# Easy-row phase: per-row records loaded once into a resident SBUF buffer instead of streamed per tile

A Trainium2 kernel in raw Bass, reviewed for correctness before it was run.

## The reference

~~~python
import numpy as np
import jax
import jax.numpy as jnp
def _softmax(x, axis=-1):
    return jax.nn.softmax(x, axis=axis)
def _gelu(x):
    return jax.nn.gelu(x, approximate=True)
def _silu(x):
    return jax.nn.silu(x)
def _sigmoid(x):
    return jax.nn.sigmoid(x)
def _layernorm(x, axis=-1, eps=1e-5):
    m = jnp.mean(x, axis=axis, keepdims=True)
    v = jnp.var(x, axis=axis, keepdims=True)
    return (x - m) / jnp.sqrt(v + eps)
def _scatter_add(tgt, idx, src, axis=0):
    return tgt.at[idx].add(src)
def _segment_sum(src, seg, n):
    return jax.ops.segment_sum(src, seg, n)
kernel_name = 'mk_adj_resnorm_d1_adj_1024_871dae'
def setup_inputs(seed: int = 0):
    np.random.seed(seed)
    _w = jnp.asarray
    def _rec_inputs():
        import jax
        import jax.numpy as jnp
        _gk = jax.random.key(seed)
        x = -0.0002928 + 1 * jax.random.normal(jax.random.fold_in(_gk, 1), (4096, 1024), jnp.float32)
        _a = jax.random.bernoulli(jax.random.fold_in(_gk, 2), 0.00195312, (4096, 4096))
        _af = _a.astype(jnp.float32)
        adj = _af
        return x, adj
    x, adj = _rec_inputs()
    def _L0_gnn_setup():
        import jax, jax.numpy as jnp
        import numpy as np
        N = 4096
        D_IN = 1024
        H = 16
        DH = D_IN // H
        ALPHA = 0.2
        MASK_VAL = -65500.0
        key = jax.random.key(seed)
        ks = jax.random.split(key, 7)
        x = jax.random.normal(ks[0], (N, D_IN), dtype=jnp.float32)
        adj = jax.random.randint(ks[1], (N, N), 0, 2).astype(jnp.float32)
        s = 1.0 / np.sqrt(D_IN)
        W_seq = jax.random.normal(ks[2], (D_IN, D_IN), dtype=jnp.float32) * s
        a1 = jax.random.normal(ks[3], (DH,), dtype=jnp.float32) / np.sqrt(DH)
        a2 = jax.random.normal(ks[4], (DH,), dtype=jnp.float32) / np.sqrt(DH)
        W_out = jax.random.normal(ks[5], (D_IN, D_IN), dtype=jnp.float32) * s
        b_out = jax.random.normal(ks[6], (D_IN,), dtype=jnp.float32) * 0.01
        return {'x': x, 'adj': adj, 'W_seq': W_seq, 'a1': a1, 'a2': a2, 'W_out': W_out, 'b_out': b_out}
    _L0_gnn_all = _L0_gnn_setup()
    _L0_gnn_in = {k: v for k, v in _L0_gnn_all.items() if k in ('W_seq', 'a1', 'a2', 'W_out', 'b_out', )}
    del _L0_gnn_all
    return {
        "x": x,
        "adj": adj,
        "L0_gnn_W_seq": _L0_gnn_in["W_seq"],
        "L0_gnn_a1": _L0_gnn_in["a1"],
        "L0_gnn_a2": _L0_gnn_in["a2"],
        "L0_gnn_W_out": _L0_gnn_in["W_out"],
        "L0_gnn_b_out": _L0_gnn_in["b_out"],
    }
def reference(x, adj, L0_gnn_W_seq, L0_gnn_a1, L0_gnn_a2, L0_gnn_W_out, L0_gnn_b_out):
    import jax
    import jax.numpy as jnp
    def _L0_gnn_ref(x, adj, W_seq, a1, a2, W_out, b_out):
        import jax, jax.numpy as jnp
        import numpy as np
        N = 4096
        D_IN = 1024
        H = 16
        DH = D_IN // H
        ALPHA = 0.2
        MASK_VAL = -65500.0
        seq = (x @ W_seq).reshape(N, H, DH)
        score1 = jnp.einsum('nhd,d->hn', seq, a1)
        score2 = jnp.einsum('nhd,d->hn', seq, a2)
        scores = score1[:, :, None] + score2[:, None, :]
        scores = jax.nn.leaky_relu(scores, negative_slope=ALPHA)
        scores = scores + (1.0 - adj)[None, :, :] * MASK_VAL
        attn = jax.nn.softmax(scores, axis=-1)
        hidden = jnp.einsum('hij,jhd->ihd', attn, seq).reshape(N, D_IN)
        hidden = hidden @ W_out + b_out
        return jax.nn.elu(hidden)
    x = _layernorm(x + _L0_gnn_ref(x, adj, L0_gnn_W_seq, L0_gnn_a1, L0_gnn_a2, L0_gnn_W_out, L0_gnn_b_out), axis=-1)
    return x
_drawn_inputs = setup_inputs
def setup_inputs(seed=0):
    import zlib
    import numpy as np
    out = dict(_drawn_inputs(seed))
    spreads = {}
    factors = {'L0_gnn_b_out': 6.668}
    for name, (base, spread) in spreads.items():
        noise = np.random.default_rng([zlib.crc32(name.encode()), seed]).standard_normal(out[name].shape)
        drawn = base * np.exp(spread * noise) if base else spread * noise
        out[name] = jnp.asarray(drawn.astype(out[name].dtype))
    for name, factor in factors.items():
        out[name] = (out[name] * factor).astype(out[name].dtype)
    return out
~~~

## The kernel before

This version passed the check below.

Parts that the change does not touch are left out, as marked.

~~~python
from contextlib import ExitStack
import concourse.bass as bass
from concourse import mybir
ALU = mybir.AluOpType
ACT = mybir.ActivationFunctionType
AX = mybir.AxisListType
F32 = mybir.dt.float32
BF16 = mybir.dt.bfloat16
F16 = mybir.dt.float16
U32 = mybir.dt.uint32
I32 = mybir.dt.int32
P = 128
HEADS = 16
ALPHA = 0.2
EPS = 1e-5
QUARTERS = 4
SLOTS = 24
HARD = SLOTS + 1
GROUP = 4
UNIT = 16
W_LIFT = 1024.0
H_LIFT = 64.0
NOWHERE = 1.0e6
R_IDX, R_VALID, R_A, R_C, R_SELF, R_LONE, R_ALL = 0, SLOTS, 2 * SLOTS, 2 * SLOTS + HEADS, 2 * SLOTS + 2 * HEADS, 2 * SLOTS + 2 * HEADS + 1, 96
def gat_layer(nc, x, adj, w_seq, a1, a2, w_out, b_out, out):
    N, D = x.shape
    NT = N // P
    KT = D // P
    SEQ = D + 2 * HEADS
    ROW = D + HEADS
    seq_d = nc.dram_tensor("seq_scratch", (N, SEQ), F32).ap()
    rec_d = nc.dram_tensor("record_scratch", (N, R_ALL), F32).ap()
    hid_d = nc.dram_tensor("hidden_scratch", (N, ROW), F32).ap()
    outer = ExitStack()
    with outer:
        def keep(name, shape, dt):
            return outer.enter_context(nc.sbuf_tensor(name, shape, dt))
# ... lines 38 to 45 left out
        with nc.sbuf_tensor("near", [P, GROUP, SEQ], F32) as near:
# ... lines 47 to 50 left out
def project_and_search(nc, x, adj, w_seq, a1, a2, seq_d, identf, identb, ones, slots, degree, N, D, NT, KT, SEQ):
    DH = D // HEADS
    SC = SEQ // 3
    QN = N // QUARTERS
    with ExitStack() as ctx:
        def sb(name, shape, dt):
            return ctx.enter_context(nc.sbuf_tensor(name, shape, dt))
        def ps(name, shape, dt):
            return ctx.enter_context(nc.psum_tensor(name, shape, dt))
        def sem(name):
            return ctx.enter_context(nc.semaphore(name))
# ... lines 62 to 103 left out
        def _(pool):
# ... lines 105 to 112 left out
            for k in range(KT):
# ... lines 114 to 116 left out
                pool.tensor_tensor(wa_tmp[:, 1, :, :], w[:, k, 0:D].rearrange("p (h d) -> p h d", h=HEADS),
                                   avec[:, 1:2, :].broadcast_to([P, HEADS, DH]), ALU.mult).then_inc(a1_mul, 1)
            pool.iota(numbered[:, 0, :].bitcast(I32), pattern=[[1, N]], base=1, channel_multiplier=0).then_inc(number_made, 1)
            pool.wait_ge(number_made, 1)
            pool.tensor_copy(number[:, :], numbered[:, 0, :].bitcast(I32)).then_inc(number_made, 1)
            pool.wait_ge(number_made, 2)
            def enumerate_columns(t, tt, par, first):
                pool.wait_ge(adj_arrived[par], 16 * (tt + 1))
                if not first:
                    pool.wait_ge(searched, t - 1)
                pool.tensor_tensor(numbered[:, par, :], adj_in[:, par, :], number[:, :], ALU.mult).then_inc(is_numbered, 1)
            enumerate_columns(0, 0, 0, True)
            enumerate_columns(1, 0, 1, True)
# ... lines 130 to 133 left out
        def _(sp):
            sp.dma_start(avec[:, 0, :], a2.partition_broadcast(P)).then_inc(a_in, 16)
            sp.dma_start(avec[:, 1, :], a1.partition_broadcast(P)).then_inc(a_in, 16)
            def loads(t, par, first):
                if not first:
                    sp.wait_ge(x_turned, t - 1)
                sp.dma_start(xin[:, par, :], x[bass.ds(t * P, P), :]).then_inc(x_in[par], 16)
                if not first:
                    sp.wait_ge(is_numbered, t - 1)
                    sp.wait_ge(summed, t - 1)
                sp.dma_start(adj_in[:, par, :], adj[bass.ds(t * P, P), :]).then_inc(adj_arrived[par], 16)
            for k in range(KT):
                sp.dma_start(w[:, k, 0:D], w_seq[k * P:(k + 1) * P, :]).then_inc(w_in[k], 16)
# ... lines 147 to 193 left out
        def _(dve):
            def weights(k):
# ... lines 196 to 198 left out
                dve.tensor_tensor(wa_tmp[:, 0, :, :], w[:, k, 0:D].rearrange("p (h d) -> p h d", h=HEADS),
                                  avec[:, 0:1, :].broadcast_to([P, HEADS, DH]), ALU.mult).then_inc(a2_mul, 1)
                dve.wait_ge(a1_mul, k + 1)
                dve.wait_ge(a2_mul, k + 1)
# ... lines 203 to 206 left out
                dve.scalar_tensor_tensor(w_lo[:, k, :], w[:, k, :], W_LIFT, w_hi[:, k, :],
                                         ALU.mult, ALU.subtract).then_inc(w_split, 1)
            def copy_xT(t, par, first):
                if not first:
# ... lines 211 to 215 left out
            def search(t, tt, par):
# ... lines 217 to 229 left out
                dve.wait_ge(summed, t + 1)
                dve.tensor_copy(degree[:, bass.ds(t, 1)], row_sum[:, par:par + 1]).then_inc(kept, 1)
                dve.drain()
            dve.wait_ge(a_in, 32)
# ... lines 234 to 250 left out
        def _(act):
# ... lines 252 to 264 left out
            def evacuate(t, tt, par, first):
                act.wait_ge(seq_done, t + 1)
                if not first:
                    act.wait_ge(seq_out[par], 16 * tt)
                act.activation(seq[:, par, :].rearrange("p (c s) -> p c s", c=3), seq_ps[:, par, :, 0:SC], ACT.Copy,
                               scale=1.0 / W_LIFT).then_inc(seq_copied, 1)
                act.wait_ge(seq_copied, t + 1)
                act.dma_start(seq_d[bass.ds(t * P, P), :], seq[:, par, :]).then_inc(seq_out[par], 16)
            for k in range(KT):
                act.wait_ge(wa_sum, 2 * (k + 1))
# ... lines 275 to 297 left out
def sort_rows(nc, seq_d, rec_d, identf, ones, slots, degree, powers, ctrl, near, N, D, NT, SEQ):
    KEYS = HARD
    KC = KEYS * NT
    HC = KC // 2
    UNITS = N // UNIT
    with ExitStack() as ctx:
        def sb(name, shape, dt):
            return ctx.enter_context(nc.sbuf_tensor(name, shape, dt))
        def ps(name, shape, dt):
            return ctx.enter_context(nc.psum_tensor(name, shape, dt))
        def sem(name):
            return ctx.enter_context(nc.semaphore(name))
# ... lines 310 to 316 left out
        expo = sb("expo", [P, NT, 2, HEADS], F32)
        record = sb("record", [P, NT, R_ALL], F32)
        self_i = sb("self_i", [P, NT], I32)
        keys_i = sb("keys_i", [P, KEYS], I32)
# ... lines 321 to 336 left out
        rank = sb("rank", [P, NT], F32)
        rank_u = sb("rank_u", [P, NT], U32)
        clipped = sb("clipped", [1, NT], F32)
        groups = sb("groups", [1, 2, NT], F32)
# ... lines 341 to 362 left out
        def _(pool):
# ... lines 364 to 367 left out
            pool.memset(all_b[:, :], 1.0).then_inc(consts, 1)
            pool.memset(record[:, :, R_LONE:R_ALL], 0.0).then_inc(consts, 1)
            pool.wait_ge(consts, 6)
            pool.affine_select(out=before[:, :], in_=all_b[:, :], compare_op=ALU.is_gt, fill=0.0,
# ... lines 372 to 374 left out
            for t in range(NT):
                pool.indirect_dma_start(rec_d, bass.IndirectOffsetOnAxis(ap=rank_u[:, t:t + 1], axis=0),
                                        record[:, t, :], None, bounds_check=N - 1).then_inc(scattered, 16)
            pool.wait_ge(scattered, 16 * NT)
# ... lines 379 to 385 left out
        def _(dve):
# ... lines 387 to 395 left out
            dve.wait_ge(consts, 7)
            done(dve.tensor_scalar(record[:, :, R_VALID:R_A], slots[:, :, :], 0.0, None, ALU.is_gt))
            done(dve.tensor_scalar(empty[:, :, :], slots[:, :, :], 0.0, NOWHERE, ALU.is_equal, ALU.mult))
            done(dve.tensor_copy(keys[:, :], keys_i[:, :]))
            done(dve.tensor_copy(last[:, :], last_i[:, :]))
            done(dve.tensor_copy(units[:, :], units_i[:, :]))
            dve.wait_ge(step, n)
            done(dve.tensor_reduce(captured[:, :], record[:, :, R_VALID:R_A], AX.X, ALU.add))
            done(dve.scalar_tensor_tensor(record[:, :, R_IDX:R_VALID].bitcast(U32), slots[:, :, :], -1.0,
                                          empty[:, :, :], ALU.add, ALU.add))
            dve.wait_ge(step, n)
            done(dve.tensor_tensor(complete[:, :], captured[:, :], degree[:, :], ALU.is_equal))
            dve.wait_ge(step, n)
            done(dve.scalar_tensor_tensor(easy[:, :], degree[:, :], 0.0, complete[:, :], ALU.is_gt, ALU.mult))
            dve.wait_ge(step, n)
            done(dve.scalar_tensor_tensor(key[:, :], degree[:, :], -float(HARD), easy[:, :], ALU.add, ALU.mult))
            dve.wait_ge(step, n)
            done(dve.tensor_scalar(keys[:, :], keys[:, :], -float(HARD), None, ALU.add))
            dve.wait_ge(step, n)
            done(dve.tensor_tensor(hot[:, :, :], key[:, None, :].broadcast_to([P, KEYS, NT]),
                                   keys[:, :, None].broadcast_to([P, KEYS, NT]), ALU.is_equal), "hot")
            done(dve.tensor_copy(record[:, :, R_SELF].bitcast(U32), self_i[:, :]))
            done(dve.tensor_scalar(record[:, :, R_LONE], degree[:, :], 0.0, None, ALU.is_equal))
            dve.wait_ge(scores_in, 16)
# ... lines 420 to 422 left out
            dve.wait_ge(step, n)
            done(dve.tensor_scalar(diag_max[:, :], identf[0:HEADS, 0:HEADS], head_max[:, 0:1], None, ALU.mult), "diag_max")
            dve.wait_ge(max_spread, 1)
            done(dve.tensor_copy(max_s2[:, :], max_ps[:, :]))
# ... lines 427 to 430 left out
            dve.wait_ge(step, n)
            done(dve.tensor_scalar(expo[:, :, 0, :], bound[:, :, :], 0.0, 1.0 - ALPHA, ALU.min, ALU.mult))
            done(dve.tensor_scalar(expo[:, :, 1, :], bound[:, :, :], 0.0, ALPHA - 1.0, ALU.max, ALU.mult), "expo")
            dve.wait_ge(counted, 1)
            done(dve.tensor_copy(total[:, :].rearrange("p (b c) -> p b c", b=2), tot_ps[:, :, 0:HC]))
# ... lines 436 to 449 left out
            dve.wait_ge(step, n)
            done(dve.tensor_tensor(place[:, :, :], total[:, :].rearrange("p (k t) -> p k t", k=KEYS), hot[:, :, :], ALU.mult))
            dve.wait_ge(step, n)
            done(dve.tensor_reduce(rank[:, :], place[:, :, :].rearrange("p k t -> p t k"), AX.X, ALU.add))
# ... lines 454 to 456 left out
            hard0 = row0[:, (HARD - 1) * NT:(HARD - 1) * NT + 1]
            done(dve.tensor_scalar(n_hard[:, :], hard0, -1.0, float(N), ALU.mult, ALU.add))
            done(dve.tensor_scalar(clipped[:, :], hard0.broadcast_to([1, NT]), -1.0, None, ALU.add))
            dve.wait_ge(step, n)
            done(dve.tensor_tensor(clipped[:, :], clipped[:, :], last[:, :], ALU.min))
            done(dve.tensor_scalar(groups[:, 0, :], last[:, :], 0.0, None, ALU.mult))
            g = 0
            for k in range(0, SLOTS, GROUP):
                dve.wait_ge(step, n)
                done(dve.scalar_tensor_tensor(groups[:, 1 - g, :], clipped[:, :], row0[:, k * NT:k * NT + 1],
# ... lines 467 to 473 left out
            cur, d = 0, 1
            while d < NT:
                dve.wait_ge(step, n)
                done(dve.tensor_tensor(starts[:, 1 - cur, d:NT], starts[:, cur, d:NT], starts[:, cur, 0:NT - d], ALU.add))
                done(dve.tensor_copy(starts[:, 1 - cur, 0:d], starts[:, cur, 0:d]))
                cur, d = 1 - cur, 2 * d
            dve.wait_ge(step, n)
            done(dve.tensor_copy(ctrl[:, 0:NT], groups[:, g, :]))
            done(dve.tensor_tensor(ctrl[:, NT:2 * NT], starts[:, cur, :], groups[:, g, :], ALU.subtract))
            done(dve.tensor_scalar(unit_on[:, :], units[:, :], n_hard[:, 0:1], None, ALU.is_lt))
            dve.wait_ge(step, n)
            done(dve.tensor_reduce(n_units[:, :], unit_on[:, :], AX.X, ALU.add))
            dve.wait_ge(step, n)
            done(dve.tensor_scalar(ctrl[:, 2 * NT:2 * NT + 1], n_units[:, :], 1.0, None, ALU.max))
            done(dve.memset(near[:, :, :], 0.0))
        @block.tensor
        def _(pe):
            pe.wait_ge(step, marks["hot"])
            for b in range(2):
                flat = hot[:, :, :].rearrange("p k t -> p (k t)")[:, b * HC:(b + 1) * HC]
                pe.matmul(pre_ps[:, b, 0:HC], before[:, :], flat, start=True, stop=True)
                mm = pe.matmul(tot_ps[:, b, 0:HC], all_b[:, :], flat, start=True, stop=True)
            mm.then_inc(counted, 1)
            pe.wait_ge(step, marks["part_max"])
            pe.transpose(small_ps[0:HEADS, :], part_max[:, :], identf[:, :]).then_inc(max_turned, 1)
            pe.wait_ge(step, marks["diag_max"])
            pe.matmul(max_ps[:, :], ones[0:HEADS, :], diag_max[:, :], start=True, stop=True).then_inc(max_spread, 1)
        @block.scalar
        def _(act):
            act.wait_ge(step, marks["shifted"])
            act.activation(powers[:, :, 0, :], shifted[:, :, :], ACT.Exp).then_inc(exp_done, 1)
            act.activation(powers[:, :, 1, :], shifted[:, :, :], ACT.Exp, scale=ALPHA).then_inc(exp_done, 1)
            act.wait_ge(step, marks["expo"])
            act.activation(record[:, :, R_A:R_SELF].rearrange("p t (s h) -> p t s h", s=2), expo[:, :, :, :],
                           ACT.Exp).then_inc(exp_done, 1)
def easy_rows(nc, seq_d, rec_d, hid_d, identf, identb, ctrl, near, N, D, NT, SEQ, ROW):
    DH = D // HEADS
    MOST = SLOTS // GROUP
    DVE_HEADS = 3 * HEADS // 4
    DVE_D = DVE_HEADS * DH
    with ExitStack() as ctx:
        def sb(name, shape, dt):
            return ctx.enter_context(nc.sbuf_tensor(name, shape, dt))
        def sem(name):
            return ctx.enter_context(nc.semaphore(name))
        rec = sb("rec", [P, 2, R_ALL], F32)
        index = sb("index", [P, GROUP], U32)
        both = sb("both", [P, GROUP, 2, HEADS], F32)
        weight = sb("slot_weight", [P, GROUP, HEADS], F32)
        prod = sb("prod", [P, GROUP, D], F32)
        wsum = sb("wsum", [P, 2, HEADS], F32)
        wsum_all = sb("wsum_all", [P, NT, HEADS], F32)
        sumsT = sb("sumsT", [P, 2, D // P, P], F32)
        zero = sb("zero", [P, 512], BF16)
        sums = sb("sums", [P, 2, ROW], F32)
        accT = ctx.enter_context(nc.psum_tensor("accT", [P, 2, D // P, P], F32))
        back_ps = ctx.enter_context(nc.psum_tensor("back_ps", [P, 2, D // P, P], F32))
        rec_in = [sem("rec_in0"), sem("rec_in1")]
        index_ready = sem("index_ready")
        near_in = [sem(f"near_in{s}") for s in range(GROUP)]
        near_done = sem("near_done")
        act_done = sem("act_done")
        both_ready = sem("both_ready")
        weight_ready = sem("weight_ready")
        wsum_ready = sem("wsum_ready")
        wsum_final = sem("wsum_final")
        wsum_copied = sem("wsum_copied")
        prod_free = sem("prod_free")
        zero_made = sem("zero_made")
        carried = sem("carried")
        acc_done = sem("acc_done")
        acc_copied = sem("acc_copied")
        turned_back = sem("turned_back")
        sums_copied = sem("sums_copied")
        sums_out = [sem("sums_out0"), sem("sums_out1")]
        block = ctx.enter_context(nc.Block())
        def tiles(eng, tile):
            tile(0, 0, 0, True)
            tile(1, 0, 1, True)
            with eng.Fori(1, NT // 2) as tt:
                tile(2 * tt, tt, 0, False)
                tile(2 * tt + 1, tt, 1, False)
        def extent(eng, t):
            return (eng.value_load(ctrl[0:1, bass.ds(t, 1)], min_val=1, max_val=MOST),
                    eng.value_load(ctrl[0:1, bass.ds(t + NT, 1)], min_val=0, max_val=MOST * NT))
        @block.sync
        def _(sp):
            def tile(t, tt, par, first):
                if not first:
                    sp.wait_ge(acc_copied, t - 1)
                sp.dma_start(rec[:, par, :], rec_d[bass.ds(t * P, P), :]).then_inc(rec_in[par], 16)
            tiles(sp, tile)
        @block.gpsimd
        def _(pool):
            def tile(t, tt, par, first):
                count, start = extent(pool, t)
                pool.wait_ge(rec_in[par], 16 * (tt + 1))
                pool.sem_inc(carried, 1)
                with pool.Fori(0, count) as u:
                    for s in range(GROUP):
                        n = (start + u) * GROUP + s
                        pool.wait_ge(near_done, n + 1)
                        pool.wait_ge(act_done, n + 1)
                        pool.tensor_copy(index[:, s:s + 1], rec[:, par, bass.ds(u * GROUP + (R_IDX + s), 1)].bitcast(U32)
                                         ).then_inc(index_ready, 1)
                        pool.wait_ge(index_ready, n + 1)
                        pool.sem_inc(carried, 1)
                        pool.indirect_dma_start(near[:, s, :], None, seq_d,
                                                bass.IndirectOffsetOnAxis(ap=index[:, s:s + 1], axis=0),
                                                bounds_check=N - 1, oob_is_err=False).then_inc(near_in[s], 16)
            tiles(pool, tile)
        @block.vector
        def _(dve):
            dve.memset(zero[:, :], 0.0).then_inc(zero_made, 1)
            for s in range(GROUP):
                dve.memset(weight[:, s, :], 0.0).then_inc(near_done, 1)
                dve.memset(both[:, s, :, :], 0.0).then_inc(act_done, 1)
                dve.memset(prod[:, s, 0:1], 0.0).then_inc(prod_free, 1)
            dve.wait_ge(near_done, GROUP)
            dve.wait_ge(act_done, GROUP)
            dve.wait_ge(prod_free, GROUP)
            def tile(t, tt, par, first):
                count, start = extent(dve, t)
                dve.memset(wsum[:, par, :], 0.0).then_inc(wsum_ready, 1)
                dve.wait_ge(rec_in[par], 16 * (tt + 1))
                dve.sem_inc(carried, 1)
                with dve.Fori(0, count) as u:
                    for s in range(GROUP):
                        n = (start + u) * GROUP + s
                        dve.wait_ge(near_in[s], (start + u + 1) * 16)
                        dve.scalar_tensor_tensor(both[:, s, :, :].rearrange("p a h -> p (a h)"), near[:, s, D:SEQ],
                                                 rec[:, par, bass.ds(u * GROUP + (R_VALID + s), 1)],
                                                 rec[:, par, R_A:R_SELF], ALU.mult, ALU.mult).then_inc(both_ready, 1)
                        dve.wait_ge(both_ready, n + 1)
                        dve.wait_ge(act_done, n + 1)
                        dve.tensor_tensor(weight[:, s, :], both[:, s, 0, :], both[:, s, 1, :], ALU.max).then_inc(weight_ready, 1)
                        dve.wait_ge(prod_free, n + 1)
                        dve.wait_ge(weight_ready, n + 1)
                        dve.tensor_tensor(prod[:, s, 0:DVE_D].rearrange("p (h d) -> p h d", h=DVE_HEADS),
                                          near[:, s, 0:DVE_D].rearrange("p (h d) -> p h d", h=DVE_HEADS),
                                          weight[:, s, 0:DVE_HEADS].rearrange("p (h o) -> p h o", o=1
                                                                              ).broadcast_to([P, DVE_HEADS, DH]),
                                          ALU.mult).then_inc(near_done, 1)
                        dve.wait_ge(wsum_ready, n + 1 + t)
                        dve.tensor_tensor(wsum[:, par, :], wsum[:, par, :], weight[:, s, :], ALU.add).then_inc(wsum_ready, 1)
                dve.wait_ge(wsum_ready, (start + count) * GROUP + t + 1)
                dve.tensor_copy(wsum_all[:, bass.ds(t, 1), :], wsum[:, par:par + 1, :]).then_inc(wsum_final, 1)
            tiles(dve, tile)
        @block.tensor
        def _(pe):
            pe.wait_ge(zero_made, 1)
            def tile(t, tt, par, first):
                count, start = extent(pe, t)
                if not first:
                    pe.wait_ge(acc_copied, t - 1)
                for c in range(2):
                    pe.matmul(accT[:, par, 4 * c:4 * (c + 1), :], identb[:, :], zero[:, :],
                              start=True, stop=False, skip_group_check=True)
                with pe.Fori(0, count) as u:
                    for s in range(GROUP):
                        n = (start + u) * GROUP + s
                        pe.wait_ge(near_done, n + 1 + GROUP)
                        pe.wait_ge(act_done, n + 1 + GROUP)
                        for c in range(D // P):
                            mm = pe.matmul(accT[:, par, c, :], prod[:, s, c * P:(c + 1) * P], identf[:, :],
                                           start=False, stop=False, is_transpose=True, skip_group_check=True)
                        mm.then_inc(prod_free, 1)
                pe.matmul(accT[:, par, 0, 0:HEADS], identb[:, :], zero[:, 0:HEADS], start=False, stop=True,
                          skip_group_check=True).then_inc(acc_done, 1)
            def turn_back(t, par, first):
                pe.wait_ge(acc_copied, t + 1)
                if not first:
                    pe.wait_ge(sums_copied, t - 1)
                for c in range(D // P):
                    mm = pe.transpose(back_ps[:, par, c, :], sumsT[:, par, c, :], identf[:, :])
                mm.then_inc(turned_back, 1)
            tile(0, 0, 0, True)
            tile(1, 0, 1, True)
# ... lines 652 to 663 left out
        def _(act):
            def columns(t, par, first):
                act.wait_ge(acc_done, t + 1)
                if not first:
                    act.wait_ge(turned_back, t - 1)
                act.copy(sumsT[:, par, :, :], accT[:, par, :, :]).then_inc(acc_copied, 1)
            def rows(t, tt, par, first):
                if not first:
                    act.wait_ge(sums_out[par], 16 * tt)
                act.wait_ge(wsum_final, t + 1)
                act.copy(sums[:, par:par + 1, D:ROW], wsum_all[:, bass.ds(t, 1), :]).then_inc(wsum_copied, 1)
                act.wait_ge(turned_back, t + 1)
                act.copy(sums[:, par, 0:D], back_ps[:, par, :, :].rearrange("p c i -> p (c i)")).then_inc(sums_copied, 1)
                act.wait_ge(sums_copied, t + 1)
                act.wait_ge(wsum_copied, t + 1)
                act.dma_start(hid_d[bass.ds(t * P, P), :], sums[:, par, :]).then_inc(sums_out[par], 16)
            def products(t):
                count, start = extent(act, t)
                with act.Fori(0, count) as u:
                    for s in range(GROUP):
                        n = (start + u) * GROUP + s
                        act.wait_ge(weight_ready, n + 1)
                        act.wait_ge(prod_free, n + 1)
# ... lines 687 to 711 left out
def hard_rows(nc, adj, seq_d, rec_d, hid_d, identf, ones, powers, ctrl, N, D, NT, ROW):
    DH = D // HEADS
    QUAD = 4
    PAIRS = HEADS // 2
    PIECES = P // UNIT
    PT = NT // PIECES
    QUAD_P = 32
    LOADS = HEADS // QUAD
    with ExitStack() as ctx:
        def sb(name, shape, dt):
            return ctx.enter_context(nc.sbuf_tensor(name, shape, dt))
        def ps(name, shape, dt):
            return ctx.enter_context(nc.psum_tensor(name, shape, dt))
        def sem(name):
            return ctx.enter_context(nc.semaphore(name))
        urec = sb("urec", [UNIT, R_ALL], F32)
        piece_i = sb("piece_i", [P, 2], I32)
        piece = sb("piece", [P, 1], F32)
        of_row = sb("of_row", [P, 2], F32)
        piece_at = sb("piece_at", [P, 1], U32)
        uadj = sb("uadj", [P, PT * P], F32)
        uadjT = sb("uadjT", [P, NT, UNIT], F32)
# ... lines 734 to 764 left out
        unit_out = sem("unit_out")
        carried = sem("carried_u")
        block = ctx.enter_context(nc.Block())
        seq_v = seq_d.rearrange("(t p) c -> p t c", p=P)
# ... lines 769 to 774 left out
        def _(sp):
            count = number(sp)
            with sp.Fori(0, count) as d:
                sp.dma_start(of_row[:, :], rec_d[bass.ds(first_row(d), UNIT), R_SELF:R_SELF + 2].rearrange("i (o c) -> i o c", o=1
                             ).broadcast_to([UNIT, PIECES, 2])).then_inc(of_row_in, 16)
                sp.dma_start(urec[:, :], rec_d[bass.ds(first_row(d), UNIT), :]).then_inc(urec_in, 16)
                for q in range(LOADS):
                    if q >= 2:
                        sp.wait_ge(pair_done, d * PAIRS + (2 * (q - 1) + 2))
                        sp.sem_inc(carried, 1)
                    sp.dma_start(values[:, q % 2, :, :], seq_v[:, :, q * QUAD * DH:(q + 1) * QUAD * DH]
                                 ).then_inc(values_in[q % 2], 16)
                sp.wait_ge(unit_copied, d + 1)
                sp.sem_inc(carried, 1)
                sp.dma_start(hid_d[bass.ds(first_row(d), UNIT), :], uhid[:, :]).then_inc(unit_out, 16)
                sp.wait_ge(unit_out, (d + 1) * 16)
                sp.sem_inc(carried, 1)
        @block.gpsimd
        def _(pool):
            count = number(pool)
            pool.iota(piece_i[:, :], pattern=[[0, 2]], base=0, channel_multiplier=1).then_inc(piece_made, 1)
            pool.sem_inc(pair_done, 2)
            pool.sem_inc(pair_copied, 2)
            with pool.Fori(0, count) as d:
                pool.wait_ge(piece_ready, d + 1)
                pool.sem_inc(carried, 1)
                pool.indirect_dma_start(uadj[:, :], None, adj_pieces,
                                        bass.IndirectOffsetOnAxis(ap=piece_at[:, 0:1], axis=0),
                                        bounds_check=N * PIECES - 1).then_inc(uadj_in, 16)
        @block.vector
        def _(dve):
# ... lines 806 to 812 left out
            with dve.Fori(0, count) as d:
                dve.wait_ge(of_row_in, (d + 1) * 16)
                dve.scalar_tensor_tensor(piece_at[:, :], of_row[:, 0:1].bitcast(U32), float(PIECES), piece[:, :],
                                         ALU.mult, ALU.add).then_inc(piece_ready, 1)
                dve.wait_ge(urec_in, (d + 1) * 16)
                for s, col in enumerate((R_A, R_C)):
                    dve.tensor_tensor(diag[:, s, :, :],
                                      urec[:, col:col + HEADS].rearrange("p (h o) -> p h o", o=1).broadcast_to([UNIT, HEADS, UNIT]),
                                      identf[0:UNIT, 0:UNIT].rearrange("p (o i) -> p o i", o=1).broadcast_to([UNIT, HEADS, UNIT]),
                                      ALU.mult).then_inc(diag_ready, 1)
                dve.wait_ge(uadj_in, (d + 1) * 16)
                dve.tensor_scalar(uadj[:, :], uadj[:, :], of_row[:, 1:2], None, ALU.max).then_inc(lone_fixed, 1)
# ... lines 825 to 829 left out
                dve.wait_ge(copied, d * 2 + 2)
                dve.sem_inc(carried, 1)
                with dve.Fori(0, PAIRS // 2) as pp:
                    for b in range(2):
                        pair = 2 * pp + b
                        n = d * (3 * PAIRS) + pair * 3
                        for part, s in ((pos, 0), (neg, 1)):
                            dve.tensor_tensor(part[:, :, :, :],
                                              factor[:, s:s + 1, bass.ds(2 * pair, 2), :].broadcast_to([P, NT, 2, UNIT]),
                                              powers[:, :, s, bass.ds(2 * pair, 2)].rearrange("p t (h o) -> p t h o", o=1
                                                                                              ).broadcast_to([P, NT, 2, UNIT]),
                                              ALU.mult).then_inc(part_ready, 1)
                        dve.wait_ge(part_ready, n + 2)
                        dve.tensor_tensor(pos[:, :, :, :], pos[:, :, :, :], neg[:, :, :, :], ALU.max).then_inc(part_ready, 1)
                        dve.wait_ge(pair_done, d * PAIRS + (pair + 1))
                        dve.wait_ge(part_ready, n + 3)
                        dve.tensor_tensor(weight[:, b, :, :, 0:UNIT], pos[:, :, :, :],
                                          uadjT[:, :, :].rearrange("p t (o i) -> p t o i", o=1).broadcast_to([P, NT, 2, UNIT]),
                                          ALU.mult).then_inc(weight_ready, 1)
                        dve.wait_ge(weight_ready, d * PAIRS + (pair + 1))
                        dve.tensor_reduce(part_sum[:, bass.ds(2 * pair, 2), :],
                                          weight[:, b, :, :, 0:UNIT].rearrange("p t h i -> p h i t"), AX.X, ALU.add
                                          ).then_inc(sum_ready, 1)
# ... lines 853 to 898 left out
def output_layer(nc, x, w_out, b_out, rec_d, hid_d, out, identf, N, D, NT, KT, ROW):
    DH = D // HEADS
    CH = D // 512
    with ExitStack() as ctx:
        def sb(name, shape, dt):
            return ctx.enter_context(nc.sbuf_tensor(name, shape, dt))
        def sem(name):
            return ctx.enter_context(nc.semaphore(name))
# ... lines 907 to 929 left out
        hT_ps = ctx.enter_context(nc.psum_tensor("hT_ps", [P, KT, P], F32))
        z_ps = ctx.enter_context(nc.psum_tensor("z_ps", [P, 2, CH, 512], F32))
# ... lines 932 to 962 left out
        def _(sp):
            sp.dma_start(bias[:, :], b_out.partition_broadcast(P)).then_inc(b_in, 16)
            sp.dma_start(own[:, :, :], rec_d[:, R_SELF:R_ALL].bitcast(U32).rearrange("(t p) c -> p t c", p=P)).then_inc(own_in, 16)
            def load(t, par, first):
                if not first:
                    sp.wait_ge(normalised, t - 1)
                sp.dma_start(hid[:, par, :], hid_d[bass.ds(t * P, P), :]).then_inc(hid_in[par], 16)
            load(0, 0, True)
            load(1, 1, True)
# ... lines 972 to 1014 left out
        def _(dve):
            def normalise(t, tt, par, first):
# ... lines 1017 to 1021 left out
                dve.tensor_tensor(normed[:, par, :].rearrange("p (h d) -> p h d", h=HEADS),
                                  hid[:, par, 0:D].rearrange("p (h d) -> p h d", h=HEADS),
                                  recip[:, par, :].rearrange("p (h o) -> p h o", o=1).broadcast_to([P, HEADS, DH]),
                                  ALU.mult).then_inc(normalised, 1)
            def copy_hT(t, par, first):
                if not first:
                    dve.wait_ge(z_done, t - 1)
                dve.wait_ge(hT_high, t + 1)
                dve.scalar_tensor_tensor(hT_lo[:, par, :, :], hT_ps[:, :, :], H_LIFT, hT_hi[:, par, :, :],
                                         ALU.mult, ALU.subtract).then_inc(hT_copied, 1)
            def finish(t, tt, par, first):
                dve.wait_ge(rstd_ready, t + 1)
                if not first:
                    dve.wait_ge(out_stored[par], 16 * tt)
                dve.tensor_scalar(fin[:, par, :], y[:, par, :], mv[:, par, 0:1], rstd[:, par:par + 1],
                                  ALU.subtract, ALU.mult).then_inc(fin_ready, 1)
            def tile(t, tt, par, first, very_first, left):
                if left >= 1:
# ... lines 1040 to 1043 left out
                dve.scalar_tensor_tensor(z[:, par, :].rearrange("p (c f) -> p c f", c=CH), z_ps[:, par, :, :],
                                         1.0 / (W_LIFT * H_LIFT), bias[:, :].rearrange("p (c f) -> p c f", c=CH),
                                         ALU.mult, ALU.add).then_inc(z_ready, 1)
                dve.wait_ge(z_ready, t + 1)
                dve.tensor_scalar(neg[:, par, :], z[:, par, :], 0.0, None, ALU.min).then_inc(neg_ready, 1)
# ... lines 1049 to 1068 left out
            for k in range(KT):
                dve.wait_ge(w_high, k + 1)
                dve.scalar_tensor_tensor(w_lo[:, k, :], w[:, k, :], W_LIFT, w_hi[:, k, :],
                                         ALU.mult, ALU.subtract).then_inc(w_split, 1)
            tile(0, 0, 0, True, True, 2)
            tile(1, 0, 1, True, False, 2)
# ... lines 1075 to 1111 left out
        def _(pool):
            pool.memset(half[:, 0:1], -0.5).then_inc(const_made, 1)
            pool.wait_ge(const_made, 1)
            def gather(t, par, first):
                if not first:
                    pool.wait_ge(pos_ready, t - 1)
                pool.tensor_copy(own_t[:, par:par + 1], own[:, bass.ds(t, 1), 0]).then_inc(own_ready, 1)
                pool.wait_ge(own_ready, t + 1)
                pool.sem_inc(carried, 1)
# ... lines 1121 to 1128 left out
            def scatter(t, tt, par, first):
                if not first:
                    pool.wait_ge(out_stored[par], 16 * tt)
                pool.tensor_copy(own_s[:, par:par + 1], own[:, bass.ds(t, 1), 0]).then_inc(own_s_ready, 1)
                pool.wait_ge(fin_ready, t + 1)
                pool.wait_ge(own_s_ready, t + 1)
# ... lines 1135 to 1165 left out
_INS = ["x", "adj", "L0_gnn_W_seq", "L0_gnn_a1", "L0_gnn_a2", "L0_gnn_W_out", "L0_gnn_b_out"]
def kernel(**inputs):
# ... lines 1168 to 1172 left out
    for name in _INS:
        a = np.ascontiguousarray(inputs[name])
        arrays[f"in_{name}_dram"] = a
        args.append(nc.dram_tensor(f"in_{name}_dram", a.shape, mybir.dt.from_np(a.dtype), kind="ExternalInput").ap())
    shape = inputs["x"].shape
    args.append(nc.dram_tensor("out_0_dram", shape, F32, kind="ExternalOutput").ap())
# ... lines 1179 to 1182 left out
~~~

## The change

The easy-row phase read a 96-word record for each row tile through a two-slot buffer, and each reload waited for an older tile to leave the accumulator. This version keeps all 32 tiles of records in SBUF as `rec[P, NT * R_ALL]`. It fills them with two DMAs, one for tile 0 so that work can start early and one for tiles 1 to 31. GpSimd and VectorE then index the flat buffer by tile, and they wait on the record semaphores only in the first two tiles. This removes a small DMA and its wait from every trip of the tile loop.

~~~diff
--- before.py
+++ after.py
@@ -515,9 +515,9 @@
         def sb(name, shape, dt):
             return ctx.enter_context(nc.sbuf_tensor(name, shape, dt))
         def sem(name):
             return ctx.enter_context(nc.semaphore(name))
-        rec = sb("rec", [P, 2, R_ALL], F32)
+        rec = sb("rec", [P, NT * R_ALL], F32)
         index = sb("index", [P, GROUP], U32)
         both = sb("both", [P, GROUP, 2, HEADS], F32)
         weight = sb("slot_weight", [P, GROUP, HEADS], F32)
         prod = sb("prod", [P, GROUP, D], F32)
@@ -557,25 +557,24 @@
             return (eng.value_load(ctrl[0:1, bass.ds(t, 1)], min_val=1, max_val=MOST),
                     eng.value_load(ctrl[0:1, bass.ds(t + NT, 1)], min_val=0, max_val=MOST * NT))
         @block.sync
         def _(sp):
-            def tile(t, tt, par, first):
-                if not first:
-                    sp.wait_ge(acc_copied, t - 1)
-                sp.dma_start(rec[:, par, :], rec_d[bass.ds(t * P, P), :]).then_inc(rec_in[par], 16)
-            tiles(sp, tile)
+            sp.dma_start(rec[:, 0:R_ALL], rec_d[0:P, :]).then_inc(rec_in[0], 16)
+            sp.dma_start(rec[:, R_ALL:NT * R_ALL].rearrange("p (t r) -> p t r", r=R_ALL),
+                         rec_d[P:N, :].rearrange("(t p) r -> p t r", p=P)).then_inc(rec_in[1], 16)
         @block.gpsimd
         def _(pool):
             def tile(t, tt, par, first):
                 count, start = extent(pool, t)
-                pool.wait_ge(rec_in[par], 16 * (tt + 1))
-                pool.sem_inc(carried, 1)
+                if first:
+                    pool.wait_ge(rec_in[par], 16)
+                    pool.sem_inc(carried, 1)
                 with pool.Fori(0, count) as u:
                     for s in range(GROUP):
                         n = (start + u) * GROUP + s
                         pool.wait_ge(near_done, n + 1)
                         pool.wait_ge(act_done, n + 1)
-                        pool.tensor_copy(index[:, s:s + 1], rec[:, par, bass.ds(u * GROUP + (R_IDX + s), 1)].bitcast(U32)
+                        pool.tensor_copy(index[:, s:s + 1], rec[:, bass.ds(t * R_ALL + u * GROUP + (R_IDX + s), 1)].bitcast(U32)
                                          ).then_inc(index_ready, 1)
                         pool.wait_ge(index_ready, n + 1)
                         pool.sem_inc(carried, 1)
                         pool.indirect_dma_start(near[:, s, :], None, seq_d,
@@ -594,17 +593,18 @@
             dve.wait_ge(prod_free, GROUP)
             def tile(t, tt, par, first):
                 count, start = extent(dve, t)
                 dve.memset(wsum[:, par, :], 0.0).then_inc(wsum_ready, 1)
-                dve.wait_ge(rec_in[par], 16 * (tt + 1))
-                dve.sem_inc(carried, 1)
+                if first:
+                    dve.wait_ge(rec_in[par], 16)
+                    dve.sem_inc(carried, 1)
                 with dve.Fori(0, count) as u:
                     for s in range(GROUP):
                         n = (start + u) * GROUP + s
                         dve.wait_ge(near_in[s], (start + u + 1) * 16)
                         dve.scalar_tensor_tensor(both[:, s, :, :].rearrange("p a h -> p (a h)"), near[:, s, D:SEQ],
-                                                 rec[:, par, bass.ds(u * GROUP + (R_VALID + s), 1)],
-                                                 rec[:, par, R_A:R_SELF], ALU.mult, ALU.mult).then_inc(both_ready, 1)
+                                                 rec[:, bass.ds(t * R_ALL + u * GROUP + (R_VALID + s), 1)],
+                                                 rec[:, bass.ds(t * R_ALL + R_A, 2 * HEADS)], ALU.mult, ALU.mult).then_inc(both_ready, 1)
                         dve.wait_ge(both_ready, n + 1)
                         dve.wait_ge(act_done, n + 1)
                         dve.tensor_tensor(weight[:, s, :], both[:, s, 0, :], both[:, s, 1, :], ALU.max).then_inc(weight_ready, 1)
                         dve.wait_ge(prod_free, n + 1)
~~~

## The check

The check is the build for the chip, then a run in the instruction-level simulator with its race detector on. The run must end, and the outputs must be finite and agree with the reference within bounds. The ways it can end:

A. it passes
B. a data race: two accesses to the same memory (SBUF, PSUM or DRAM) that nothing orders, a PSUM bank conflict among them
C. a semaphore race: a wait that different increments can meet, or an increment or clear that is not ordered with a wait and can change what the wait sees
D. deadlock or hang: instructions wait on each other for ever, whether the build finds the cycle, the simulator stops, or the run times out
E. NaN or inf turns up in an output or on the way
F. wrong values: finite, but they differ from the reference by more than the check allows
G. a read of memory that was never written or still holds another tile's data, or an access out of bounds
H. the build refuses the kernel: no space, an operand or instruction that the hardware rules do not allow, or a check of the builder such as low-precision accumulation
I. the chip stops the program with an error

## The review, before the run

**Layout.** The second DMA writes `rec[:, R_ALL:NT * R_ALL]` viewed as [128, 31, 96]. Its source is `rec_d[P:N, :].rearrange("(t p) r -> p t r", p=P)`, where 3968 / 128 = 31. So `rec[p, t*96 + c]` holds `rec_d[t*128 + p, c]`, which is what both readers assume. Partitions come from dim 0 on the SBUF side and the last dim is a contiguous 384 bytes. That gives 8 × 31 = 248 data descriptors per engine, far below the 65,535 limit in the Trainium skill's "DMA: Bandwidth & Descriptors".

**Indices.** `R_A` is 48 and `2 * HEADS` is 32, so the new slice covers 48..79, the old `R_A:R_SELF`. The largest scalar index is 31·96 + 5·4 + 24 + 3 = 3023, and the largest slice end is 31·96 + 80 = 3056. Both are below 3072. If the builder bounds `u` loosely, the limit is unchanged, because the last tile has the same 96-word window as before.

**Order of record writes and reads.**
- Tile 0 has `first` true and `par` 0, so it waits `rec_in[0]` ≥ 16 and reads only columns 0..95. The second DMA may still be writing, but only from column 96 up.
- Tile 1 has `first` true and `par` 1, so it waits `rec_in[1]` ≥ 16.
- Tiles 2 to 31 follow tile 1 in program order on both GpSimd and VectorE, so they inherit that wait.
- Each semaphore receives exactly one increment of 16, and no later wait asks for 32.
- Nothing rewrites `rec`, so dropping `sp.wait_ge(acc_copied, t - 1)` leaves no write-after-read hazard.
- A detector that widened dynamic slices to the whole row would object in tile 0. The same widening would already flag `wsum_all[:, bass.ds(t, 1), :]`, written by VectorE while ScalarE reads another tile.

**Source.** All scatters into `rec_d` finish in the previous phase under `pool.wait_ge(scattered, 16 * NT)`. The old loads of tiles 0 and 1 relied on that same boundary.

**Lost throttle.** The old reload kept VectorE and GpSimd from entering tile t before tile t-2 was copied out. Each buffer was checked without it:
- `near[:, s]` and `index[:, s]`: GpSimd still waits `near_done` and `act_done` ≥ n+1, which cover slot n-4 on both consumers.
- `both[:, s]`: `near_in[s]` follows those waits, so the older read is done.
- `weight[:, s]`: `act_done` ≥ n+1 covers ScalarE; earlier `near_done` and `wsum_ready` waits cover VectorE's reads.
- `prod[:, s]`: `prod_free` ≥ n+1 is kept, so VectorE stays within four slots of TensorE.
- `accT`: TensorE has its own `pe.wait_ge(acc_copied, t - 1)`.
- `wsum[:, par]`: only VectorE touches it. Its memset came before the removed wait, so that wait never ordered it against the copy two tiles earlier. With t+1 memsets and n adds, the wait on n+1+t is exact.
- `wsum_all`: each tile has its own slot, so running ahead overwrites nothing.

**Deadlock.** Waits were only removed or made easier, and the two loads depend on nothing in this phase. No new cycle can form.

**Phase end.** Both DMAs are awaited by GpSimd and VectorE before the block ends, so none is in flight when the buffer is released.

**Space.** `rec` grows from 768 to 12,288 bytes per partition. With `near` and `prod` near 16 KiB each and `sumsT` and `sums` near 8 KiB each, the phase stays well under the roughly 208 KiB usable in the Trainium skill's "SBUF — State Buffer".

**Numerics.** The arithmetic and its order are unchanged, and index words still move as raw bits.

**Least trusted place.** `scalar_tensor_tensor` now has a register-held offset on both its pointer scalar and its second tensor. The scalar was already dynamic, and the hard-row `tensor_tensor` already takes two dynamic inputs (`factor` and `powers`). Sums of loop values already occur in `n`. Register pressure rises by about one value per tile.

Chances: A 93%, B 2%, C 1%, D 0.5%, E 0.5%, F 0.5%, G 0.5%, H 1.5%, I 0.5%.

Forecast: A

## The result

The version passed the check.

## Which parts matter

Each of these was run through the same check:

- the change without its part at lines 561 to 565 (from `def tile(t, tt, par, first):`) of the kernel before: was refused by the build ("IndexError: too many indices for AP: access pattern is 2-dimensional, but 3 were indexed /   line 559, in easy_rows: @block.sync /   line 565, in _: tiles(sp, tile)")
- the change without its part at lines 570 to 571 (from `pool.wait_ge(rec_in[par], 16 * (tt + 1))`) of the kernel before: deadlocked ("DeadlockException: Deadlock detected! / simulate(): machine quiescent with 5 timeline(s) still parked — deadlock: /   core 0 I-1609: parked on SemWait { wait: SyncWait { sync_type: semaphore, id: 142, ant_name: Some("rec_in0"), wait_mode: sem_ge_reg, wait_value: None, wait_reg: Some("Pool_tmp_1606") }, receive_overhead_ns: 8 }")
- the change without its part at lines 598 to 599 (from `dve.wait_ge(rec_in[par], 16 * (tt + 1))`) of the kernel before: deadlocked ("DeadlockException: Deadlock detected! / simulate(): machine quiescent with 5 timeline(s) still parked — deadlock: /   core 0 I-1725: parked on SemWait { wait: SyncWait { sync_type: semaphore, id: 149, ant_name: Some("near_done"), wait_mode: sem_ge_reg, wait_value: None, wait_reg: Some("Pool_tmp_1722") }, receive_overhead_ns: 8 }")

## Why

**The counts of the record semaphores.** SyncE now issues two DMAs, and each gives 16 to its own semaphore: `.then_inc(rec_in[0], 16)` and `.then_inc(rec_in[1], 16)`. Both readers ask only for that, under `if first:` with `wait_ge(rec_in[par], 16)`. Tile 0 waits on `rec_in[0]` and tile 1 on `rec_in[1]`.

Two runs show that the readers had to change together with the loader.

- With the old wait left on GpSimd, the first trip of the tile loop has `tt` = 1 and `par` = 0, so `16 * (tt + 1)` asks for 32. SyncE's only increment of `rec_in[0]` is the 16 of its first DMA, so nobody can supply the rest. The tool shows the wait parked on `rec_in0`, with a register for its value. This is a missing increment and not a cycle.
- With the old wait left on VectorE, VectorE by the same count needs 32 before the inner loop of tile 2. Its `near_done` increments for tile 2 come later in its code. GpSimd's wait `near_done` ≥ `n + 1` opens each slot. The four initial increments let GpSimd through the first four slots of tile 2, and the next slot needs a product that VectorE has not made. The tool shows a GpSimd register waiting on `near_done`. VectorE's own place is inferred from the code, because its line is not printed.

**Tiles 2 to 31.** They have no record wait of their own. GpSimd and VectorE both run tile 1 before the loop, so the wait on `rec_in[1]` precedes every later read, and the second DMA fills all of tiles 1 to 31. Waiting only in tile 0 would leave tiles 1 to 31 unordered against that DMA (not run).

**Tile 0 beside the second DMA.** GpSimd and VectorE read columns below `R_ALL` in tile 0, while the second DMA writes from `R_ALL` up. The passing run, with the race detector on, accepts this. Sharing one semaphore between the two DMAs, with tile 0 still waiting for 16, would break it, since partial increments of both could add up to 16 (not run).

**Layout.** `"(t p) r -> p t r"` puts row t·128 + p at column t·96 of partition p. The readers use `t * R_ALL`. A `(p t)` order would hand over other rows' records and give wrong values (not run). The run with the old loader kept was refused with "too many indices for AP". It shows only that the flat shape and the three-index load cannot stand together, and says nothing about ordering.

**The removed throttle.** SyncE's `acc_copied` wait used to hold back GpSimd and VectorE through the reloads. The waits that guard the reused buffers remain: `near_done` and `act_done` for `near` and `index`, `prod_free` for `prod`, and TensorE's own `pe.wait_ge(acc_copied, t - 1)` for `accT`. `wsum_all` has a slot per tile. `rec` is never rewritten, so it needs no release.

**Not settled.** No run weakens one of those remaining waits, moves the `if first:` boundary or changes the indices. The role of `carried` is not isolated. Whether the change saves time is not shown.

## On a chip

The new ordering rests on waits for the full count of 16, one DMA per semaphore, which the Trainium skill's "DMA: Bandwidth & Descriptors" gives as the point where all data has landed. The simulator pass does not show a chip run of the 31-tile load, nor whether it beats the small loads that it replaces; nothing shown settles either.

## The review in hindsight

The forecast was right. The deciding step was the count: "Each semaphore receives exactly one increment of 16, and no later wait asks for 32." Both runs that put an old reader wait back deadlock, and a wait for 32 is what the code gives there. The list of buffers under "Lost throttle" was also needed, because the deleted `acc_copied` wait had held back engines that never named it; the pass agrees with that list.

One step was firmer than its support. The statement that a detector which widened dynamic slices "would already flag `wsum_all[:, bass.ds(t, 1), :]`" depends on how ScalarE orders its work, and part of that code is left out. It could suggest that precise slices are tracked, but could not prove it. The remark that register pressure rises by about one value per tile was likewise an estimate without a line behind it. Neither changed the outcome.

## What to carry to other kernels

When per-trip loads become one load up front, recount every wait on the load's semaphore: a wait that still grows with the trip asks for increments that no longer exist, and the run deadlocks. The engine named in the deadlock message may be one step away from the stale wait, so follow the semaphore it waits on back to the engine that should raise it. Also list which engines the removed reload used to hold back, and find the wait that now guards each buffer they reuse.
